# A change to a kernel

A Trainium2 kernel in Tile. Each change is traced through the code before it is run; then its result is given, and at the end why.

## The inputs

From the reference program:

~~~python
kernel_name = 'mk_perceiver_d1_seqx_r4_3a2d67'
~~~

The reference program's inputs, by name, type and shape:

~~~text
x: float32 [64, 64, 256]
ctx_1024: float32 [64, 256, 256]
L0_xattn_Wq: float32 [256, 256]
L0_xattn_bq: float32 [256]
L0_xattn_Wk: float32 [256, 256]
L0_xattn_bk: float32 [256]
L0_xattn_Wv: float32 [256, 256]
L0_xattn_bv: float32 [256]
L0_xattn_Wo: float32 [256, 256]
L0_xattn_bo: float32 [256]
L0_attn_w_qkv: float32 [256, 768]
L0_attn_b_qkv: float32 [768]
L0_attn_w_out: float32 [256, 256]
L0_attn_b_out: float32 [256]
L0_ffn_w_gate: float32 [1024, 256]
L0_ffn_w_up: float32 [1024, 256]
L0_ffn_w_down: float32 [256, 1024]
~~~

## The kernel

This version passes the check below.

~~~python
from contextlib import ExitStack
import concourse.bass as bass
import concourse.tile as tile
from concourse import mybir
from concourse._compat import with_exitstack
F32 = mybir.dt.float32
BF16 = mybir.dt.bfloat16
AF = mybir.ActivationFunctionType
ALU = mybir.AluOpType
AX = mybir.AxisListType
PSUM = bass.MemoryType.PSUM
P = 128
D = 256
H = 16
E = D // H
KC = D // P
NJ = P // (2 * E)
B = 64
T = 64
S = 256
SC = S // P
G = 8
NG = B // G
NT = G * T
NI = NT // P
FF = 1024
FC = FF // P
MAGIC = 12582912.0
NEG = -3.0e38
EPS = 1e-5
@with_exitstack
def tile_perceiver(ctx: ExitStack, tc: tile.TileContext, a: dict, out: bass.AP):
    nc = tc.nc
    order = ctx.enter_context(ExitStack())
    const = ctx.enter_context(tc.tile_pool(name="const", bufs=1))
    io = ctx.enter_context(tc.tile_pool(name="io", bufs=3))
    act = ctx.enter_context(tc.tile_pool(name="act", bufs=2))
    att = ctx.enter_context(tc.tile_pool(name="att", bufs=2))
    small = ctx.enter_context(tc.tile_pool(name="small", bufs=4))
    ps_sc = ctx.enter_context(tc.tile_pool(name="ps_sc", bufs=1, space=PSUM))
    ps_mm = ctx.enter_context(tc.tile_pool(name="ps_mm", bufs=4, space=PSUM))
    def mm_tile(name, dtype=F32):
        return ps_mm.tile([P, 512 if dtype == F32 else 1024], dtype, tag="mm", name=name)
    def constant(name, dtype=F32, eng=None):
        src = a[name]
        t = const.tile(list(src.shape), dtype, name=name)
        (eng or nc.scalar).dma_start(t, src)
        return t
    def load_x(g):
        t = io.tile([P, NI, D], F32, tag="x", name=f"x_{g}", bufs=4)
        nc.sync.dma_start(t, a["x"][g])
        return t
    def load_ctx(bp):
        t = io.tile([P, KC, 2 * S], F32, tag="cT", name=f"cT_{bp}", bufs=2)
        nc.sync.dma_start(t, a["ctx"][bp])
        return t
    cTs = {0: load_ctx(0)}
    wT = {n: constant("w" + n, eng=nc.sync) for n in "kv"}
    bkc = constant("bk_c")
    xs = {0: load_x(0)}
    ident = constant("ident")
    wT["q"] = constant("wq", eng=nc.sync)
    par = constant("par")
    qpar = constant("qpar")
    bqc, bqkc = constant("bq_c"), constant("bqk_c")
    bqc, bqkc = constant("bq_c"), constant("bqk_c")
    sel = constant("sel", BF16)
    cTs[1] = load_ctx(1)
    wT["o"] = constant("wo", eng=nc.sync)
    causal = constant("causal")
    bvc, bv2c = constant("bv_c"), constant("bv2_c")
    brow = att.tile([P, 2, D], F32, tag="PT", name="brow")
    for i, name in enumerate(("bo_r", "bo2_r")):
        nc.scalar.dma_start(brow[:, i, :], a[name])
    xs[1] = load_x(1)
    wqkv = constant("wqkv", eng=nc.sync)
    wout = constant("wout", eng=nc.sync)
    ident16 = const.tile([P, P], BF16, name="ident16")
    nc.vector.tensor_copy(ident16, ident)
    magic = const.tile([P, 1], F32, name="magic")
    nc.gpsimd.memset(magic, MAGIC)
    mhalf = const.tile([P, NI], F32, name="mhalf")
    nc.gpsimd.memset(mhalf, -0.5)
    ones = const.tile([P, P], F32, name="ones")
    nc.gpsimd.memset(ones, 1.0)
    def query_bias(col, name):
        t = const.tile([P, KC, 2], F32, name=name)
        for hg in range(KC):
            nc.vector.tensor_scalar(t[:, hg, :], qpar, col[:, hg:hg + 1], None, ALU.mult)
        return t
    bqm, bqm2 = query_bias(bqc, "bqm"), query_bias(bqkc, "bqm2")
    def out_bias(w, vcol, brow, name):
        rep = att.tile([P, KC, P], F32, tag="PS", name=f"rep_{name}")
        nc.vector.tensor_copy(rep, vcol.unsqueeze(2).to_broadcast([P, KC, P]))
        pm = mm_tile(f"ob_{name}")
        for kc in range(KC):
            nc.tensor.matmul(pm[:, 0:D], rep[:, kc, :], w[:, kc, :], start=(kc == 0),
                             stop=(kc == KC - 1))
        t = const.tile([P, D], F32, name=name)
        nc.vector.tensor_tensor(t, pm[:, 0:D], brow, ALU.add)
        return t
    msl = []
    for i in range(2):
        t = const.tile([P, NJ, 32], BF16, name=f"msl_{i}")
        nc.gpsimd.memset(t, 0.0)
        msl.append(t)
    def load_quantised(name, ni, no, eng):
        raw = att.tile([P, ni, no], F32, tag="PT", name=f"wffn_{name}")
        eng.dma_start(raw, a["w" + name])
        flat = raw.rearrange("p c d -> p (c d)")
        part = small.tile([P, 1], F32, tag="wpart", name=f"wpart_{name}")
        nc.vector.tensor_reduce(part, flat, AX.X, ALU.add, apply_absolute_value=True)
        total = mm_tile(f"wtotal_{name}")
        nc.tensor.matmul(total[:, 0:1], ones, part, start=True, stop=True)
        unit = const.tile([P, 1], F32, name=f"unit_{name}")
        nc.vector.tensor_scalar(unit, total[:, 0:1], 1.0 / (P * ni * no), EPS, ALU.mult, ALU.max)
        scale = small.tile([P, 1], F32, tag="wscale", name=f"wscale_{name}")
        nc.vector.reciprocal(scale, unit)
        nc.vector.tensor_scalar(flat, flat, scale, MAGIC, ALU.mult, ALU.add)
        nc.vector.tensor_scalar(flat, flat, MAGIC + 1.0, MAGIC - 1.0, ALU.min, ALU.max)
        t = const.tile([P, ni, no], BF16, name=f"wq_{name}")
        nc.gpsimd.tensor_scalar(t.rearrange("p c d -> p (c d)"), flat, MAGIC, None, ALU.subtract)
        return t, unit
    def ln_stats(src, name, mv, tiles):
        for i in tiles:
            st = small.tile([P, 6], F32, tag="st", name=f"st_{name}_{i}")
            nc.vector.bn_stats(st, src[:, i, :])
            nc.vector.bn_aggr(mv[:, i, :], st)
    def ln_rstd(mv, name):
        var = small.tile([P, NI], F32, tag="var", name=f"var_{name}")
        nc.gpsimd.tensor_scalar(var, mv[:, :, 1], EPS, None, ALU.add)
        y = small.tile([P, NI], F32, tag="rstd", name=f"rstd_{name}")
        nc.gpsimd.tensor_tensor(y, var, mhalf, ALU.pow)
        t = small.tile([P, NI], F32, tag="newton", name=f"newton_{name}")
        nc.gpsimd.tensor_tensor(t, y, y, ALU.mult)
        nc.gpsimd.tensor_tensor(t, t, var, ALU.mult)
        nc.gpsimd.tensor_scalar(t, t, -0.5, 1.5, ALU.mult, ALU.add)
        nc.gpsimd.tensor_tensor(y, y, t, ALU.mult)
        return y
    def ln_apply(src, mv, y, name):
        xn = act.tile([P, NI, D], F32, tag="xn", name=f"xn_{name}", bufs=2)
        for i in range(NI):
            nc.vector.tensor_scalar(xn[:, i, :], src[:, i, :], mv[:, i, 0:1], y[:, i:i + 1],
                                    ALU.subtract, ALU.mult)
        return xn
    def moments(name):
        return small.tile([P, NI, 2], F32, tag="mv", name=f"mv_{name}")
    def transposed(src, name, t, kc):
        pt = mm_tile(f"tp_{name}_{kc}")
        for i in range(NI):
            nc.tensor.transpose(pt[:, i * P:(i + 1) * P], src[:, i, kc * P:(kc + 1) * P], ident)
        nc.scalar.copy(t[:, kc, :], pt)
    def features(w, c0, src, name):
        pm = mm_tile(name)
        for kc in range(KC):
            nc.tensor.matmul(pm, w[:, kc, c0:c0 + P], src[:, kc, :], start=(kc == 0),
                             stop=(kc == KC - 1))
        return pm
    def queries(w, bias, xnT, name, qm, hg):
        pm = features(w, hg * P, xnT, f"q_{name}_{hg}")
        for h in range(2):
            nc.scalar.activation(qm[:, hg, :, h, :], pm.rearrange("p (b q) -> p b q", q=T),
                                 AF.Identity, bias=bias[:, hg, h:h + 1], scale=qpar[:, h:h + 1])
    def keys(w, c0, bias, src, name, kT, hg):
        pm = features(w, c0 + hg * P, src, f"k_{name}_{hg}")
        nc.scalar.activation(kT[:, hg, :], pm, AF.Identity, bias=bias)
    def values(w, c0, src, name, v, i0):
        pm = mm_tile(f"v_{name}_{i0}")
        for i in range(2):
            for kc in range(KC):
                nc.tensor.matmul(pm[:, i * D:(i + 1) * D],
                                 src[:, kc, (i0 + i) * P:(i0 + i + 1) * P],
                                 w[:, kc, c0:c0 + D], start=(kc == 0), stop=(kc == KC - 1))
        nc.scalar.copy(v[:, i0:i0 + 2, :], pm.rearrange("p (i d) -> p i d", d=D))
    def add_projected(w, yT, xg, name, i):
        pm = mm_tile(f"o_{name}_{i}")
        for kc in range(KC):
            nc.tensor.matmul(pm[:, 0:D], yT[:, kc, i * P:(i + 1) * P], w[:, kc, :], start=(kc == 0),
                             stop=(kc == KC - 1))
        later.append((0.5, lambda: nc.vector.tensor_tensor(xg[:, i, :], pm[:, 0:D], xg[:, i, :],
                                                           ALU.add)))
    def add_bias(xg, bias, i0):
        nc.gpsimd.tensor_tensor(xg[:, i0:i0 + 2, :], xg[:, i0:i0 + 2, :],
                                bias.unsqueeze(1).to_broadcast([P, 2, D]), ALU.add)
    def scores_max(n, qm, kT):
        sc = ps_sc.tile([P, NJ, 512], F32, tag="sc", name=f"sc_{n}")
        b, k0 = n % G, (n % 2) * S
        for hg in range(KC):
            for j in range(NJ):
                r = slice(2 * E * j, 2 * E * (j + 1))
                nc.tensor.matmul(sc[:, j, hg * S:(hg + 1) * S],
                                 qm[r, hg, b, :, :].rearrange("p h q -> p (h q)"),
                                 kT[r, hg, k0:k0 + S], start=True, stop=True)
        nm = small.tile([P, NJ, KC], F32, tag="nm", name=f"nm_{n}")
        nc.vector.tensor_reduce(nm, sc.rearrange("p j (c s) -> p j c s", s=S), AX.X, ALU.max,
                                negate=True)
        ms = msl[n % 2]
        nc.vector.tensor_copy(ms[:, :, 0:KC], nm)
        nc.vector.tensor_tensor(nm, nm, ms[:, :, 0:KC], ALU.subtract)
        nc.vector.tensor_copy(ms[:, :, KC:2 * KC], nm)
        nc.vector.tensor_tensor(ms[:, :, 2 * KC:3 * KC], nm, ms[:, :, KC:2 * KC], ALU.subtract)
        return ms
    def max_rows(n, ms):
        pt = mm_tile(f"mtp_{n}", BF16)
        nc.tensor.transpose(pt[:, 0:P], ms.rearrange("p j s -> p (j s)"), ident16)
        mT = small.tile([P, P], BF16, tag="mT", name=f"mT_{n}", bufs=2)
        nc.scalar.copy(mT, pt[:, 0:P])
        return mT
    def probabilities(n, qm, kT, mT):
        b, k0 = n % G, (n % 2) * S
        sc = ps_sc.tile([P, NJ, 512], F32, tag="sc", name=f"scT_{n}")
        for hg in range(KC):
            for j in range(NJ):
                r = slice(2 * E * j, 2 * E * (j + 1))
                nc.tensor.matmul(sc[:, j, hg * S:(hg + 1) * S], sel[r, hg, :],
                                 mT[r, :].unsqueeze(1).to_broadcast([2 * E, SC, P]),
                                 start=True, stop=False, skip_group_check=True)
            for c in range(SC):
                for j in range(NJ):
                    r = slice(2 * E * j, 2 * E * (j + 1))
                    o = hg * S + c * P
                    nc.tensor.matmul(sc[:, j, o:o + P], kT[r, hg, k0 + c * P:k0 + (c + 1) * P],
                                     qm[r, hg, b, :, :].rearrange("p h q -> p (h q)"),
                                     start=False, stop=True, skip_group_check=True)
        pT = att.tile([P, NJ, KC, SC, P], F32, tag="PT", name=f"PT_{n}")
        pS = att.tile([P, NJ, KC, P], F32, tag="PS", name=f"PS_{n}")
        for j in range(0, NJ, 2):
            nc.scalar.activation(pT[:, j:j + 2].rearrange("p j c k n -> p j (c k n)"), sc[:, j:j + 2, :],
                                 AF.Exp)
            nc.gpsimd.tensor_tensor(pS[:, j:j + 2], pT[:, j:j + 2, :, 0, :], pT[:, j:j + 2, :, 1, :],
                                    ALU.add)
        return pT, pS
    def cross_av(n, pT, pS, v, yT):
        av = mm_tile(f"av_{n}")
        for hg in range(KC):
            for c in range(SC):
                for j in range(NJ):
                    d0 = hg * P + 2 * E * j
                    nc.tensor.matmul(av[2 * E * j:2 * E * (j + 1), hg * P:(hg + 1) * P],
                                     v[:, (n % 2) * SC + c, d0:d0 + 2 * E], pT[:, j, hg, c, :],
                                     start=(c == 0), stop=(c == SC - 1))
        for hg in range(KC):
            for j in range(NJ):
                nc.tensor.matmul(av[2 * E * j:2 * E * (j + 1), D + hg * P:D + (hg + 1) * P],
                                 ones[:, 0:2 * E], pS[:, j, hg, :], start=True, stop=True)
        a4 = av.rearrange("p (c h q) -> p c h q", h=2, q=T)
        t = small.tile([P, 2 * KC, T], F32, tag="keep", name=f"keep_{n}", bufs=2)
        nc.scalar.activation(t, a4[:, :, 0, :], AF.Copy, scale=par[:, 0:1])
        later.append((1.4, lambda: cross_out(n, a4, t, yT)))
    def cross_out(n, a4, t, yT):
        nc.vector.scalar_tensor_tensor(t, a4[:, :, 1, :], par[:, 1:2], t, ALU.mult, ALU.add)
        nc.vector.reciprocal(t[:, KC:, :], t[:, KC:, :])
        b = n % G
        nc.vector.tensor_tensor(yT[:, :, b * T:(b + 1) * T], t[:, 0:KC, :], t[:, KC:, :], ALU.mult)
    def later_stats(src, name, mv, tiles):
        later.append((0.6 * len(tiles), lambda: ln_stats(src, name, mv, tiles)))
    def self_attention(g, xg, yTa):
        nm = f"s{g}"
        d, s, pTs = {}, {}, {}
        def add_cross(i):
            if not i:
                d["mv"] = moments(nm)
            add_projected(wT["o"], yTa, xg, f"a{g}", i)
            later_stats(xg, nm, d["mv"], (i,))
        def root():
            d["y"] = ln_rstd(d["mv"], nm)
        def norm():
            d["xn"] = ln_apply(xg, d["mv"], d["y"], nm)
        def turn(kc):
            if not kc:
                d["xnT"] = act.tile([P, KC, NT], F32, tag="xnT", name=f"xnT_{nm}")
            transposed(d["xn"], nm, d["xnT"], kc)
        def query(hg):
            if not hg:
                d["qm"] = act.tile([P, KC, G, 2, T], F32, tag="sqm", name=f"sqm_{g}", bufs=1)
            queries(wqkv, bqm2, d["xnT"], nm, d["qm"], hg)
        def key(hg):
            if not hg:
                d["kT"] = act.tile([P, KC, NT], F32, tag="skT", name=f"skT_{g}", bufs=1)
            keys(wqkv, D, bqkc[:, KC + hg:KC + hg + 1], d["xnT"], nm, d["kT"], hg)
        def value(i0):
            if not i0:
                d["v"] = act.tile([P, NI, D], F32, tag="sv", name=f"sv_{g}", bufs=1)
            values(wqkv, 2 * D, d["xnT"], nm, d["v"], i0)
        def scores(hg, j0):
            scs = [mm_tile(f"ssc_{g}_{hg}_{j0 + i}") for i in range(2)]
            for b in range(G):
                for h in range(2):
                    for i in range(2):
                        r = slice(2 * E * (j0 + i), 2 * E * (j0 + i + 1))
                        nc.tensor.matmul(scs[i][h * T:(h + 1) * T, b * T:(b + 1) * T],
                                         d["qm"][r, hg, b, h, :], d["kT"][r, hg, b * T:(b + 1) * T],
                                         start=True, stop=True)
            for i in range(2):
                later.append((1.4, lambda i=i: masked(hg, j0 + i, scs[i])))
        def masked(hg, j, sc):
            k = f"{nm}_{hg}_{j}"
            t = s[hg, j] = att.tile([P, G, T], F32, tag="s", name=f"s_{k}", bufs=4)
            nc.vector.tensor_tensor(t, sc.rearrange("p (b k) -> p b k", k=T),
                                    causal.unsqueeze(1).to_broadcast([P, G, T]), ALU.add)
            mx = small.tile([P, G], F32, tag="smax", name=f"smax_{k}")
            nc.vector.tensor_reduce(mx, t, AX.X, ALU.max)
            nc.gpsimd.tensor_tensor(t, t, mx.unsqueeze(2).to_broadcast([P, G, T]), ALU.subtract)
        def exps(hg, j0):
            for j in (j0, j0 + 1):
                nc.scalar.activation(s[hg, j], s[hg, j], AF.Exp)
        def normalise(hg, j0):
            for j in (j0, j0 + 1):
                later.append((0.85, lambda j=j: divided(hg, j)))
        def divided(hg, j):
            t = s[hg, j]
            tot = small.tile([P, G], F32, tag="stot", name=f"stot_{nm}_{hg}_{j}")
            nc.vector.reduce_sum(tot, t, axis=AX.X)
            nc.vector.reciprocal(tot, tot)
            nc.gpsimd.tensor_tensor(t, t, tot.unsqueeze(2).to_broadcast([P, G, T]), ALU.mult)
        def transpose(hg, j0):
            for j in (j0, j0 + 1):
                t = s.pop((hg, j))
                pt = mm_tile(f"stp_{g}_{hg}_{j}")
                for bp in range(G // 2):
                    nc.tensor.transpose(pt[:, bp * P:(bp + 1) * P],
                                        t[:, 2 * bp:2 * bp + 2, :].rearrange("p b k -> p (b k)"),
                                        ident)
                pT = pTs[hg, j] = att.tile([P, G // 2, P], F32, tag="spT", name=f"spT_{g}_{hg}_{j}",
                                           bufs=4)
                nc.scalar.copy(pT.rearrange("p b n -> p (b n)"), pt)
        def product(hg):
            if not hg:
                d["yT"] = act.tile([P, KC, NT], F32, tag="yT", name=f"yT_{nm}", bufs=3)
            av = [mm_tile(f"sav_{g}_{hg}_{bl}") for bl in range(2)]
            for bp in range(G // 2):
                for bl in range(2):
                    r = slice(bl * T, (bl + 1) * T)
                    for j in range(NJ):
                        d0 = hg * P + 2 * E * j
                        nc.tensor.matmul(av[bl][2 * E * j:2 * E * (j + 1), bp * P:(bp + 1) * P],
                                         d["v"][r, bp, d0:d0 + 2 * E], pTs[hg, j][r, bp, :], start=True,
                                         stop=True)
            for bl in range(2):
                a4 = av[bl].rearrange("p (bp h q) -> p bp h q", h=2, q=T)
                t = small.tile([P, G // 2, T], F32, tag="skeep", name=f"skeep_{g}_{hg}_{bl}", bufs=2)
                nc.scalar.activation(t, a4[:, :, 0, :], AF.Copy, scale=par[:, 0:1])
                later.append((0.5, lambda bl=bl, a4=a4, t=t: keep(hg, bl, a4, t)))
        def keep(hg, bl, a4, t):
            y4 = d["yT"][:, hg, :].rearrange("p (bp bl q) -> p bp bl q", bl=2, q=T)
            nc.vector.scalar_tensor_tensor(y4[:, :, bl, :], a4[:, :, 1, :], par[:, 1:2], t, ALU.mult,
                                           ALU.add)
        def add_self(i):
            if not i:
                mvs[g] = moments(f"f{g}")
            add_projected(wout, d["yT"], xg, nm, i)
            later_stats(xg, f"f{g}", mvs[g], (i,))
        def step(pe, lag, *calls):
            return pe, lag, lambda: [f(*k) for f, *k in calls]
        return [
            *(step(True, 1, (add_cross, i)) for i in range(NI)), step(False, 1, (root,)),
            step(False, 2, (norm,)), step(True, 1, (turn, 0)), step(True, 1, (turn, 1)),
            step(True, 1, (query, 0)),
            step(True, 1, (key, 0)), step(True, 1, (query, 1)), step(True, 1, (key, 1)),
            step(True, 1, (scores, 0, 0)), step(True, 1, (value, 0)), step(True, 1, (scores, 0, 2)),
            step(True, 1, (value, 2), (exps, 0, 0)), step(False, 1, (normalise, 0, 0), (exps, 0, 2)),
            step(True, 2, (transpose, 0, 0), (normalise, 0, 2)), step(True, 1, (scores, 1, 0)),
            step(True, 1, (transpose, 0, 2)), step(True, 1, (scores, 1, 2)),
            step(True, 1, (product, 0), (exps, 1, 0)), step(False, 1, (normalise, 1, 0), (exps, 1, 2)),
            step(True, 2, (transpose, 1, 0), (normalise, 1, 2)), step(False, 1, (add_bias, xg, bo2_r, 0)),
            step(True, 1, (transpose, 1, 2)), step(True, 1, (product, 1), (add_bias, xg, bo2_r, 2)),
            *(step(True, 1, (add_self, i)) for i in range(NI))]
    def row_scale(src, name):
        k = src.shape[1]
        amax = small.tile([P, k], F32, tag=f"amax{k}", name=f"amax_{name}")
        nc.vector.tensor_reduce(amax, src, AX.X, ALU.max, apply_absolute_value=True)
        nc.vector.tensor_scalar(amax, amax, EPS, None, ALU.max)
        scale = small.tile([P, k], F32, tag=f"qscale{k}", name=f"qscale_{name}")
        nc.vector.reciprocal(scale, amax)
        nc.vector.tensor_scalar(scale, scale, 127.0, None, ALU.mult)
        unit = small.tile([P, k], F32, tag=f"qunit{k}", name=f"qunit_{name}")
        nc.vector.tensor_scalar(unit, amax, 1.0 / 127.0, None, ALU.mult)
        return scale, unit
    def ffn(g, xg):
        nm = f"f{g}"
        d, h, hqs, units, scs = {}, {}, {}, {}, {}
        def root():
            d["mv"] = mvs.pop(g)
            d["y"] = ln_rstd(d["mv"], nm)
        def norm():
            d["xn"] = ln_apply(xg, d["mv"], d["y"], nm)
        def row_scales():
            later.append((2.3, scale_rows))
        def scale_rows():
            scale, unit = row_scale(d["xn"], f"x{g}")
            u = d["u"] = small.tile([P, 2, NI], F32, tag="units", name=f"units_{g}", bufs=2)
            nc.vector.tensor_scalar(u[:, 0, :], unit, g_unit, None, ALU.mult)
            nc.vector.tensor_scalar(u[:, 1, :], unit, u_unit, None, ALU.mult)
            for i in range(NI):
                nc.vector.tensor_scalar(d["xn"][:, i, :], d["xn"][:, i, :], scale[:, i:i + 1], MAGIC,
                                        ALU.mult, ALU.add)
        def round_rows():
            d["q"] = act.tile([P, NI, D], BF16, tag="q", name=f"q_{nm}", bufs=1)
            nc.vector.tensor_scalar(d["q"], d["xn"], MAGIC, 127.0, ALU.subtract, ALU.min)
        def turn_rows():
            pt = mm_tile(f"qtp_{nm}", BF16)
            for i in range(NI):
                for kc in range(KC):
                    o = (i * KC + kc) * P
                    nc.tensor.transpose(pt[:, o:o + P], d["q"][:, i, kc * P:(kc + 1) * P], ident16)
            qT = d["qT"] = act.tile([P, NI, KC, P], BF16, tag="qT", name=f"qT_{nm}", bufs=1)
            nc.scalar.copy(qT.rearrange("p i k n -> p (i k n)"), pt)
        def gate_up(i, n0):
            gate, up = mm_tile(f"gate_{nm}_{i}_{n0}"), mm_tile(f"up_{nm}_{i}_{n0}")
            for w, pm in ((wg, gate), (wu, up)):
                for kc in range(KC):
                    nc.tensor.matmul(pm, d["qT"][:, i, kc, :], w[:, kc, n0:n0 + 512],
                                     start=(kc == 0), stop=(kc == KC - 1))
            if not n0:
                h[i] = act.tile([P, 1, FF], F32, tag="h", name=f"h_{nm}_{i}")
            sl = act.tile([P, 512], F32, tag="silu", name=f"silu_{nm}_{i}_{n0}")
            nc.scalar.activation(sl, gate, AF.Silu, scale=d["u"][:, 0, i:i + 1])
            later.append((0.75, lambda: nc.vector.scalar_tensor_tensor(
                h[i][:, 0, n0:n0 + 512], up, d["u"][:, 1, i:i + 1], sl, ALU.mult, ALU.mult)))
        def scale_hidden(i):
            scs[i], units[i] = row_scale(h[i], f"h{nm}_{i}")
            nc.vector.tensor_tensor(units[i], units[i], d_unit, ALU.mult)
        def round_hidden(i):
            nc.scalar.activation(h[i], h[i], AF.Identity, scale=scs[i], bias=magic)
            later.append((0.8, lambda: subtract(i)))
        def subtract(i):
            hq = hqs[i] = act.tile([P, FF], BF16, tag="hq", name=f"hq_{nm}_{i}", bufs=1)
            nc.vector.tensor_scalar(hq, h[i][:, 0, :], MAGIC, 127.0, ALU.subtract, ALU.min)
        def turn_hidden(i):
            pt = mm_tile(f"hqtp_{nm}_{i}", BF16)
            for k in range(FC):
                nc.tensor.transpose(pt[:, k * P:(k + 1) * P], hqs[i][:, k * P:(k + 1) * P], ident16)
            t = hqs[i] = act.tile([P, FC, P], BF16, tag="hqT", name=f"hqT_{nm}_{i}")
            nc.scalar.copy(t.rearrange("p k n -> p (k n)"), pt)
        def down(i):
            pm = mm_tile(f"down_{nm}_{i}")
            for k in range(FC):
                nc.tensor.matmul(pm[:, 0:D], hqs[i][:, k, :], wd[:, k, :], start=(k == 0),
                                 stop=(k == FC - 1))
            later.append((0.5, lambda: nc.vector.scalar_tensor_tensor(
                xg[:, i, :], pm[:, 0:D], units[i], xg[:, i, :], ALU.mult, ALU.add)))
        def first_half(i):
            if i >= 2 and i - 2 < NI:
                round_hidden(i - 2)
            if i < NI:
                gate_up(i, 0)
            if i >= 3:
                down(i - 3)
        def second_half(i):
            if i < NI:
                gate_up(i, 512)
            if 0 < i <= NI:
                later.append((2.1, lambda: scale_hidden(i - 1)))
            if i >= 2:
                turn_hidden(i - 2)
        def store():
            nc.gpsimd.dma_start(out[g], xg)
        steps = [(False, 1, root), (False, 2, norm), (False, 1, row_scales), (False, 2, round_rows),
                 (True, 1, turn_rows)]
        for i in range(NI + 3):
            steps.append((True, 1, lambda i=i: first_half(i)))
            if i < NI + 2:
                steps.append((True, 1, lambda i=i: second_half(i)))
        return steps + [(False, 1, store)]
    LEFT = 4
    streams = [[], []]
    count = [1, 1]
    ready = [0, 0]
    place = [0]
    later = []
    owner = [None]
    def flush(us=1e9):
        while later and us > 0:
            t, f = later.pop(0)
            us -= t
            f()
    def run(k):
        if any(o == k for o in owner[1:]):
            flush()
            del owner[1:]
        _, _, f = streams[k].pop(0)
        had = len(later)
        f()
        if len(later) > had:
            owner.append(k)
        if streams[k]:
            ready[k] = place[0] + streams[k][0][1]
    def fill():
        place[0] += 1
        able = [k for k in range(2) if len(streams[k]) > LEFT * k and ready[k] <= place[0]]
        for k in list(able):
            if not streams[k][0][0]:
                run(k)
                if not streams[k] or ready[k] > place[0] or not streams[k][0][0]:
                    able.remove(k)
        if able:
            run(max(able, key=lambda k: (not k and len(streams[0]) > count[0] - NI,
                                         len(streams[k]) / count[k] - 0.25 * k)))
    def finish(k):
        flush()
        while streams[k]:
            run(k)
            flush()
    def begin(k, steps):
        if not streams[k]:
            ready[k] = place[0]
        streams[k] += steps
        count[k] = len(steps)
    mvs = {}
    qms, kTs, vs, yTs = {}, {}, {}, {}
    def prepare(g):
        nm = f"a{g}"
        mv = moments(nm)
        for i0 in range(0, NI, 2):
            later_stats(xs[g], nm, mv, (i0, i0 + 1))
        yield
        y = ln_rstd(mv, nm)
        yield
        xn = ln_apply(xs[g], mv, y, nm)
        yield
        xnT = act.tile([P, KC, NT], F32, tag="xnT", name=f"xnT_{nm}")
        for kc in range(KC):
            transposed(xn, nm, xnT, kc)
        qms[g] = act.tile([P, KC, G, 2, T], F32, tag="qm", name=f"qm_{g}")
        yTs[g] = act.tile([P, KC, NT], F32, tag="yT", name=f"yT_a{g}", bufs=3)
        yield
        for hg in range(KC):
            queries(wT["q"], bqm, xnT, nm, qms[g], hg)
            if g:
                add_bias(xs[g], bo_r, 2 * hg)
            yield
    def project(bp, half):
        if half == 0:
            kTs[bp] = att.tile([P, KC, 2 * S], F32, tag="kT", name=f"kT_{bp}")
        if half < 2:
            keys(wT["k"], 0, bkc[:, half:half + 1], cTs[bp], f"a{bp}", kTs[bp], half)
        if half == 2:
            vs[bp] = att.tile([P, 2 * SC, D], F32, tag="v", name=f"v_{bp}")
        if half >= 2:
            values(wT["v"], 0, cTs[bp], f"a{bp}", vs[bp], 2 * (half - 2))
        if half == 3 and bp + 2 < B // 2:
            cTs[bp + 2] = load_ctx(bp + 2)
    order.enter_context(tc.manual_schedule(engines={
        mybir.EngineType.PE, mybir.EngineType.Activation, mybir.EngineType.DVE,
        mybir.EngineType.Pool}))
    first = prepare(0)
    for _ in range(3):
        next(first)
        flush()
    for half in range(4):
        project(0, half)
    for _ in first:
        pass
    ms = scores_max(0, qms[0], kTs[0])
    bo_r = out_bias(wT["o"], bvc, brow[:, 0, :], "bo_r1")
    ahead = iter(())
    for n in range(B):
        g, b, bp = n // G, n % G, n // 2
        mT = max_rows(n, ms)
        flush()
        if b == 0 and g:
            finish(0)
            begin(0, self_attention(g - 1, xs[g - 1], yTs[g - 1]))
            if g > 1:
                begin(1, ffn(g - 2, xs[g - 2]))
        fill()
        if b == 2:
            next(ahead, None)
        flush()
        pT, pS = probabilities(n, qms[g], kTs[bp], mT)
        fill()
        flush()
        if bp + 1 < B // 2:
            project(bp + 1, 2 * (n % 2))
        fill()
        flush()
        if n + 1 < B:
            ms = scores_max(n + 1, qms[(n + 1) // G], kTs[(n + 1) // 2])
        cross_av(n, pT, pS, vs[bp], yTs[g])
        next(ahead, None)
        fill()
        if bp + 1 < B // 2:
            project(bp + 1, 2 * (n % 2) + 1)
        fill()
        if b == 1 and g + 1 < NG:
            if g > 2:
                while len(streams[1]) > count[1]:
                    run(1)
            if g:
                xs[g + 1] = load_x(g + 1)
            ahead = prepare(g + 1)
        if n == 0:
            bo2_r = out_bias(wout, bv2c, brow[:, 1, :], "bo_r2")
        elif n == 1:
            for i0 in range(0, NI, 2):
                add_bias(xs[0], bo_r, i0)
        elif n == 2:
            wg, g_unit = load_quantised("gate", KC, FF, nc.sync)
        elif n == 4:
            wu, u_unit = load_quantised("up", KC, FF, nc.sync)
        elif n == 6:
            wd, d_unit = load_quantised("down", FC, D, nc.sync)
    finish(0)
    begin(0, self_attention(NG - 1, xs[NG - 1], yTs[NG - 1]))
    begin(1, ffn(NG - 2, xs[NG - 2]))
    while streams[0]:
        fill()
        flush()
    begin(1, ffn(NG - 1, xs[NG - 1]))
    finish(1)
    order.close()
def _layouts(inputs):
    import ml_dtypes
    import numpy as np
    def f(name):
        return np.asarray(inputs[name], dtype=np.float32)
    def tiles(w):
        return w.reshape(w.shape[0] // P, P, w.shape[1]).transpose(1, 0, 2)
    def column(v):
        return v.reshape(-1, P).T
    def row(v):
        return np.broadcast_to(v, (P, v.shape[0]))
    bqkv = f("L0_attn_b_qkv")
    first = (np.arange(P) // E) % 2 == 0
    par = np.stack([first, ~first], 1).astype(np.float32)
    slot = np.arange(P) % 32
    sel = np.stack([(slot < 3 * KC) & (slot % KC == hg) for hg in range(KC)], 1)
    q = np.arange(P) % T
    r = {
        "x": f("x").reshape(NG, NI, P, D).transpose(0, 2, 1, 3),
        "ctx": f("ctx_1024").reshape(B // 2, 2 * S, KC, P).transpose(0, 3, 2, 1),
        "ident": np.eye(P, dtype=np.float32),
        "par": par,
        "qpar": par * E ** -0.5,
        "sel": np.broadcast_to(sel[:, :, None], (P, KC, P)).astype(ml_dtypes.bfloat16),
        "causal": np.where(np.arange(T)[None, :] <= q[:, None], 0.0, NEG).astype(np.float32),
        "bq_c": column(f("L0_xattn_bq")), "bk_c": column(f("L0_xattn_bk")),
        "bv_c": column(f("L0_xattn_bv")), "bo_r": row(f("L0_xattn_bo")),
        "bqk_c": column(bqkv[:2 * D]), "bv2_c": column(bqkv[2 * D:]),
        "bo2_r": row(f("L0_attn_b_out")),
        "wqkv": tiles(f("L0_attn_w_qkv")), "wout": tiles(f("L0_attn_w_out")),
        "wgate": tiles(f("L0_ffn_w_gate").T), "wup": tiles(f("L0_ffn_w_up").T),
        "wdown": tiles(f("L0_ffn_w_down").T),
    }
    for n in "qkvo":
        r["w" + n] = tiles(f("L0_xattn_W" + n).T)
    return {k: np.ascontiguousarray(v) for k, v in r.items()}
def kernel(**inputs):
    import concourse.bacc as _bacc
    import concourse.tile as _tile
    from concourse import mybir as _mybir
    from concourse.bass_utils import run_bass_kernel_spmd as _run
    nc = _bacc.Bacc("TRN2", target_bir_lowering=False, num_devices=1)
    arrays, args = {}, {}
    for name, arr in _layouts(inputs).items():
        arrays[f"in_{name}_dram"] = arr
        args[name] = nc.dram_tensor(f"in_{name}_dram", arr.shape, _mybir.dt.from_np(arr.dtype),
                                    kind="ExternalInput").ap()
    out = nc.dram_tensor("out_0_dram", (NG, P, NI, D), F32, kind="ExternalOutput").ap()
    with _tile.TileContext(nc) as tc:
        tile_perceiver(tc, args, out)
    r = _run(nc, [arrays], core_ids=[0])
    got = r.results[0]["out_0_dram"].reshape(NG, P, NI, D)
    return got.transpose(0, 2, 1, 3).reshape(B, T, D)
~~~

## The check

Each version is built for the chip and then run in the instruction-level simulator with its race detector on. The run must end, and the outputs must be finite and agree with the reference within bounds. A version can fail by a data race, a semaphore race, a deadlock, NaN or inf, wrong values, a read of memory that it has not written, or a refusal by the build. The simulator fills memory that was never written with NaN and refuses most reads of bytes that still belong to an earlier tile. Tile gives a tile its slot at its first write; tiles of one tag take their slots in the order in which the code first writes them, while other ready work may be reordered; a deadlock over slots is found when the kernel is built.

## Change 1, to the kernel above

~~~diff
--- before.py
+++ after.py
@@ -177,8 +177,7 @@
         for kc in range(KC):
             nc.tensor.matmul(pm[:, 0:D], yT[:, kc, i * P:(i + 1) * P], w[:, kc, :], start=(kc == 0),
                              stop=(kc == KC - 1))
-        later.append((0.5, lambda: nc.vector.tensor_tensor(xg[:, i, :], pm[:, 0:D], xg[:, i, :],
-                                                           ALU.add)))
+        leave(0, lambda: nc.vector.tensor_tensor(xg[:, i, :], pm[:, 0:D], xg[:, i, :], ALU.add))
     def add_bias(xg, bias, i0):
         nc.gpsimd.tensor_tensor(xg[:, i0:i0 + 2, :], xg[:, i0:i0 + 2, :],
                                 bias.unsqueeze(1).to_broadcast([P, 2, D]), ALU.add)
@@ -246,14 +245,14 @@
         a4 = av.rearrange("p (c h q) -> p c h q", h=2, q=T)
         t = small.tile([P, 2 * KC, T], F32, tag="keep", name=f"keep_{n}", bufs=2)
         nc.scalar.activation(t, a4[:, :, 0, :], AF.Copy, scale=par[:, 0:1])
-        later.append((1.4, lambda: cross_out(n, a4, t, yT)))
+        leave(1, lambda: cross_out(n, a4, t, yT))
     def cross_out(n, a4, t, yT):
         nc.vector.scalar_tensor_tensor(t, a4[:, :, 1, :], par[:, 1:2], t, ALU.mult, ALU.add)
         nc.vector.reciprocal(t[:, KC:, :], t[:, KC:, :])
         b = n % G
         nc.vector.tensor_tensor(yT[:, :, b * T:(b + 1) * T], t[:, 0:KC, :], t[:, KC:, :], ALU.mult)
     def later_stats(src, name, mv, tiles):
-        later.append((0.6 * len(tiles), lambda: ln_stats(src, name, mv, tiles)))
+        leave(0, lambda: ln_stats(src, name, mv, tiles))
     def self_attention(g, xg, yTa):
         nm = f"s{g}"
         d, s, pTs = {}, {}, {}
@@ -292,7 +291,7 @@
                                          d["qm"][r, hg, b, h, :], d["kT"][r, hg, b * T:(b + 1) * T],
                                          start=True, stop=True)
             for i in range(2):
-                later.append((1.4, lambda i=i: masked(hg, j0 + i, scs[i])))
+                leave(0, lambda i=i: masked(hg, j0 + i, scs[i]))
         def masked(hg, j, sc):
             k = f"{nm}_{hg}_{j}"
             t = s[hg, j] = att.tile([P, G, T], F32, tag="s", name=f"s_{k}", bufs=4)
@@ -306,7 +305,7 @@
                 nc.scalar.activation(s[hg, j], s[hg, j], AF.Exp)
         def normalise(hg, j0):
             for j in (j0, j0 + 1):
-                later.append((0.85, lambda j=j: divided(hg, j)))
+                leave(1, lambda j=j: divided(hg, j))
         def divided(hg, j):
             t = s[hg, j]
             tot = small.tile([P, G], F32, tag="stot", name=f"stot_{nm}_{hg}_{j}")
@@ -340,7 +339,7 @@
                 a4 = av[bl].rearrange("p (bp h q) -> p bp h q", h=2, q=T)
                 t = small.tile([P, G // 2, T], F32, tag="skeep", name=f"skeep_{g}_{hg}_{bl}", bufs=2)
                 nc.scalar.activation(t, a4[:, :, 0, :], AF.Copy, scale=par[:, 0:1])
-                later.append((0.5, lambda bl=bl, a4=a4, t=t: keep(hg, bl, a4, t)))
+                leave(1, lambda bl=bl, a4=a4, t=t: keep(hg, bl, a4, t))
         def keep(hg, bl, a4, t):
             y4 = d["yT"][:, hg, :].rearrange("p (bp bl q) -> p bp bl q", bl=2, q=T)
             nc.vector.scalar_tensor_tensor(y4[:, :, bl, :], a4[:, :, 1, :], par[:, 1:2], t, ALU.mult,
@@ -359,11 +358,11 @@
             step(True, 1, (key, 0)), step(True, 1, (query, 1)), step(True, 1, (key, 1)),
             step(True, 1, (scores, 0, 0)), step(True, 1, (value, 0)), step(True, 1, (scores, 0, 2)),
             step(True, 1, (value, 2), (exps, 0, 0)), step(False, 1, (normalise, 0, 0), (exps, 0, 2)),
-            step(True, 2, (transpose, 0, 0), (normalise, 0, 2)), step(True, 1, (scores, 1, 0)),
-            step(True, 1, (transpose, 0, 2)), step(True, 1, (scores, 1, 2)),
+            step(True, 3, (transpose, 0, 0), (normalise, 0, 2)), step(True, 1, (scores, 1, 0)),
+            step(True, 2, (transpose, 0, 2)), step(True, 1, (scores, 1, 2)),
             step(True, 1, (product, 0), (exps, 1, 0)), step(False, 1, (normalise, 1, 0), (exps, 1, 2)),
-            step(True, 2, (transpose, 1, 0), (normalise, 1, 2)), step(False, 1, (add_bias, xg, bo2_r, 0)),
-            step(True, 1, (transpose, 1, 2)), step(True, 1, (product, 1), (add_bias, xg, bo2_r, 2)),
+            step(True, 3, (transpose, 1, 0), (normalise, 1, 2)), step(False, 1, (add_bias, xg, bo2_r, 0)),
+            step(True, 2, (transpose, 1, 2)), step(True, 1, (product, 1), (add_bias, xg, bo2_r, 2)),
             *(step(True, 1, (add_self, i)) for i in range(NI))]
     def row_scale(src, name):
         k = src.shape[1]
@@ -385,7 +384,7 @@
         def norm():
             d["xn"] = ln_apply(xg, d["mv"], d["y"], nm)
         def row_scales():
-            later.append((2.3, scale_rows))
+            leave(0, scale_rows)
         def scale_rows():
             scale, unit = row_scale(d["xn"], f"x{g}")
             u = d["u"] = small.tile([P, 2, NI], F32, tag="units", name=f"units_{g}", bufs=2)
@@ -415,14 +414,13 @@
                 h[i] = act.tile([P, 1, FF], F32, tag="h", name=f"h_{nm}_{i}")
             sl = act.tile([P, 512], F32, tag="silu", name=f"silu_{nm}_{i}_{n0}")
             nc.scalar.activation(sl, gate, AF.Silu, scale=d["u"][:, 0, i:i + 1])
-            later.append((0.75, lambda: nc.vector.scalar_tensor_tensor(
-                h[i][:, 0, n0:n0 + 512], up, d["u"][:, 1, i:i + 1], sl, ALU.mult, ALU.mult)))
+            leave(1, lambda: nc.vector.scalar_tensor_tensor(
+                h[i][:, 0, n0:n0 + 512], up, d["u"][:, 1, i:i + 1], sl, ALU.mult, ALU.mult))
         def scale_hidden(i):
             scs[i], units[i] = row_scale(h[i], f"h{nm}_{i}")
             nc.vector.tensor_tensor(units[i], units[i], d_unit, ALU.mult)
-        def round_hidden(i):
+        def scale_up(i):
             nc.scalar.activation(h[i], h[i], AF.Identity, scale=scs[i], bias=magic)
-            later.append((0.8, lambda: subtract(i)))
         def subtract(i):
             hq = hqs[i] = act.tile([P, FF], BF16, tag="hq", name=f"hq_{nm}_{i}", bufs=1)
             nc.vector.tensor_scalar(hq, h[i][:, 0, :], MAGIC, 127.0, ALU.subtract, ALU.min)
@@ -437,30 +435,30 @@
             for k in range(FC):
                 nc.tensor.matmul(pm[:, 0:D], hqs[i][:, k, :], wd[:, k, :], start=(k == 0),
                                  stop=(k == FC - 1))
-            later.append((0.5, lambda: nc.vector.scalar_tensor_tensor(
-                xg[:, i, :], pm[:, 0:D], units[i], xg[:, i, :], ALU.mult, ALU.add)))
+            leave(0, lambda: nc.vector.scalar_tensor_tensor(
+                xg[:, i, :], pm[:, 0:D], units[i], xg[:, i, :], ALU.mult, ALU.add))
         def first_half(i):
+            if i >= 3:
+                turn_hidden(i - 3)
             if i >= 2 and i - 2 < NI:
-                round_hidden(i - 2)
+                scale_up(i - 2)
             if i < NI:
                 gate_up(i, 0)
-            if i >= 3:
-                down(i - 3)
         def second_half(i):
             if i < NI:
                 gate_up(i, 512)
+            if i >= 3:
+                down(i - 3)
+            if i >= 2 and i - 2 < NI:
+                leave(0, lambda: subtract(i - 2))
             if 0 < i <= NI:
-                later.append((2.1, lambda: scale_hidden(i - 1)))
-            if i >= 2:
-                turn_hidden(i - 2)
+                leave(0, lambda: scale_hidden(i - 1))
         def store():
             nc.gpsimd.dma_start(out[g], xg)
         steps = [(False, 1, root), (False, 2, norm), (False, 1, row_scales), (False, 2, round_rows),
                  (True, 1, turn_rows)]
         for i in range(NI + 3):
-            steps.append((True, 1, lambda i=i: first_half(i)))
-            if i < NI + 2:
-                steps.append((True, 1, lambda i=i: second_half(i)))
+            steps += [(True, 1, lambda i=i: first_half(i)), (True, 1, lambda i=i: second_half(i))]
         return steps + [(False, 1, store)]
     LEFT = 4
     streams = [[], []]
@@ -469,24 +467,25 @@
     place = [0]
     later = []
     owner = [None]
-    def flush(us=1e9):
-        while later and us > 0:
-            t, f = later.pop(0)
-            us -= t
+    def leave(delay, f):
+        later.append((place[0] + delay, owner[0], f))
+    def flush(whose=None):
+        go = [e for e in later if whose == "all" or e[0] <= place[0] or (whose is not None and
+                                                                        e[1] == whose)]
+        later[:] = [e for e in later if e not in go]
+        for _, _, f in go:
             f()
     def run(k):
-        if any(o == k for o in owner[1:]):
-            flush()
-            del owner[1:]
+        flush(k)
+        owner[0] = k
         _, _, f = streams[k].pop(0)
-        had = len(later)
         f()
-        if len(later) > had:
-            owner.append(k)
+        owner[0] = None
         if streams[k]:
             ready[k] = place[0] + streams[k][0][1]
     def fill():
         place[0] += 1
+        flush()
         able = [k for k in range(2) if len(streams[k]) > LEFT * k and ready[k] <= place[0]]
         for k in list(able):
             if not streams[k][0][0]:
@@ -497,10 +496,10 @@
             run(max(able, key=lambda k: (not k and len(streams[0]) > count[0] - NI,
                                          len(streams[k]) / count[k] - 0.25 * k)))
     def finish(k):
-        flush()
+        flush("all")
         while streams[k]:
             run(k)
-            flush()
+            flush("all")
     def begin(k, steps):
         if not streams[k]:
             ready[k] = place[0]
@@ -511,8 +510,7 @@
     def prepare(g):
         nm = f"a{g}"
         mv = moments(nm)
-        for i0 in range(0, NI, 2):
-            later_stats(xs[g], nm, mv, (i0, i0 + 1))
+        ln_stats(xs[g], nm, mv, range(NI))
         yield
         y = ln_rstd(mv, nm)
         yield
@@ -579,6 +577,7 @@
         cross_av(n, pT, pS, vs[bp], yTs[g])
         next(ahead, None)
         fill()
+        flush()
         if bp + 1 < B // 2:
             project(bp + 1, 2 * (n % 2) + 1)
         fill()
~~~

### Trace

1. The diff, in order.
 - `add_projected`, `cross_av`, `later_stats`, `scores`, `normalise`, `product`: `later.append((us, f))` becomes `leave(delay, f)`, with delay 0 or 1. PSUM tag "mm" (4 banks) and tags "keep", "skeep", "s" have readers among these closures.
 - `self_attention` steps: the lags of four `transpose` steps rise by one.
 - `ffn`: `row_scales`, `gate_up` and `down` use `leave`. `round_hidden` is split into `scale_up` (ACT) and `subtract` (DVE). `first_half` and `second_half` are rearranged, and there is one more step. Tags "h", "hq", "hqT", "silu".
 - `leave`, `flush`, `run`, `fill`, `finish`: due-by-place queue with an owner.
 - `prepare`: `ln_stats` is emitted at once over all `NI` tiles.
 - Main loop: one extra `flush()` after the fourth `fill()` argument point, before the second `project`.

2. Queue mechanics. `leave` stores `(place[0] + delay, owner[0], f)`. A bare `flush()` emits entries with due place at most `place[0]`. `flush(k)` also emits everything owned by stream k, and `flush("all")` empties the list. `run(k)` begins with `flush(k)`, so every closure a step left is emitted before the next step of the same stream. Is stream 0 lost because 0 is falsy? The test is `whose is not None`, so 0 works. Entries from `cross_av` have owner `None` and delay 1, and the next `fill()` increments `place[0]` and flushes them. No closure calls `leave` itself, so rebuilding `later` before calling them drops nothing.

3. Does `prepare` read x too early? `xs[g+1] = load_x(g+1)` precedes `prepare(g + 1)`, and the first `next(ahead)` comes at b == 2. For g = 0, `xs[0]` and `xs[1]` are loaded in the prologue. `ln_stats` writes `mv` for tiles 0..3 before the following `ln_rstd`, so that read is covered.

4. PSUM tag "mm", 4 banks. Does a deferred reader hold a bank across a cycle? Take `product` run by the third `fill`: `sav0`, `sav1` are left with delay 1, then `cross_av` writes `av`, and at b == 4 `prepare` writes `tp0`, `tp1`. The fifth tile may have to take the bank of `sav0`, whose last reader is the DVE `keep`, emitted at the next `fill`. Between them `prepare` puts only PE transposes and ACT copies, and `keep` waits on an ACT copy already issued. PE may then wait on DVE, but DVE does not wait on those transposes, so no cycle is formed. `gate_up` at the same place holds only `up`, which is lighter; `gate` is read by the Silu at once.

5. Attention tiles. Tag "s" has 4 slots. `masked(1, 0)` needs the slots that `transpose(0, 0)` reads last, and that step stands before `scores(1, 0)`. `transpose(0, 2)` likewise stands before `scores(1, 2)`. `divided` for a pair is emitted by `flush(0)` no later than the start of the next step, hence before its `transpose`. The longer lags only postpone steps; `finish(0)` still drains the stream.

6. Now `ffn`, whose tile `h[i] = act.tile([P, 1, FF], F32, tag="h", ...)` has no `bufs`, so it takes the pool's `bufs=2`. `h[2]` therefore needs the slot of `h[0]`. `h[i]` is first written by the DVE closure of `gate_up(i, 0)`, `scalar_tensor_tensor(h[i][:, 0, n0:n0 + 512], ...)`.

7. Emission order by hand.
 - `first_half(0)`, `second_half(0)`: both halves of `h[0]`; the second is emitted at the latest when `first_half(1)` runs.
 - `first_half(1)`, `second_half(1)`: `h[1]`; then `leave(0, scale_hidden(0))`.
 - `first_half(2)`: `flush(1)` has emitted `scale_hidden(0)`. `turn_hidden` is not called as i < 3. `scale_up(0)` puts the ACT operation on `h[0]`, in place. `gate_up(2, 0)` leaves the DVE write of `h[2]` with delay 1.
 - `second_half(2)`: `run(1)` first does `flush(1)`, or an earlier `fill` has already flushed. Either way the DVE write of `h[2]` is emitted before this body starts. The body then does `gate_up(2, 512)` and only then `leave(0, lambda: subtract(i - 2))`, that is `subtract(0)`.
 
 So DVE carries: write `h[2]` first half, and afterwards `subtract(0)`, which reads `h[0][:, 0, :]`.

8. Does anything release `h[0]` before the write of `h[2]`? Its accessors are the two `gate_up(0, ...)` writes, the reduction in `scale_hidden(0)`, `scale_up(0)` and `subtract(0)`. The last is a read, and it sits behind the `h[2]` write on the same engine. The `h[2]` write waits for the slot of `h[0]`; that slot waits for `subtract(0)`; `subtract(0)` is queued behind the write. This is a cycle on one engine.

9. Could reordering rescue it? `order.enter_context(tc.manual_schedule(engines={... DVE ...}))` lists DVE and stays open until `order.close()`, so DVE is placed in written order. The Trainium skill also gives the VectorE queue as strict FIFO, so hardware would not swap the two either. In the version before, `round_hidden(0)` left `subtract(0)` ahead of the `gate_up(2, 0)` closure in `first_half(2)`, so the read of `h[0]` came first; the split moved it one half-step too late.

10. Is the step reached? `ffn(0)` is begun at n = 16 (g = 2, `begin(1, ffn(g - 2, ...))`), and its steps are run by `fill`, or by the `while len(streams[1]) > count[1]: run(1)` loop at the latest. Every `ffn(g)` has the same order, so no schedule of fills avoids it: `flush(1)` at the start of `run(1)` fixes it.

11. Remaining places. `hq` has one slot: `subtract(0)` writes it, and `turn_hidden(0)` reads it in `first_half(3)`, before `subtract(1)` is left in `second_half(3)`. `units[0]` is used by the closure of `down(0)`, emitted before `scale_hidden(2)`, with 4 slots. The store at the end is preceded by `flush(1)`, which emits the last `down` addition. These close.

12. Weighing: PSUM holding and the queue's ownership come out clean. The single fault is the two-slot "h" ring, with `h[2]` written before the last read of `h[0]` on an engine held in written order. It is certain for the first `ffn`, and a slot cycle is found at build. The forecast is a deadlock; the remaining doubt is that the text of `manual_schedule` is not printed.

Verdict before the run: it deadlocks (chance of passing: 7 in 100).

### Result

The version deadlocked.

~~~text
DeadlockException: Deadlock detected!
Tile x_4_4118 (needed by I-4119, InstDMACopy from kernel.py::51) is waiting for a slot of tag 'x' of pool 'io' (bufs=4); all of that tag's slots are held by x_0_84, x_1_117, x_2_1328, x_3_2635.
Tile cT_13_3454 (needed by I-3455, InstDMACopy from kernel.py::55) is waiting for a slot of tag 'cT' of pool 'io' (bufs=2); all of that tag's slots are held by cT_11_2627, cT_12_2991.
Tile h_f0_2_3337 (needed by I-3355, InstTensorScalarPtr from kernel.py::417) is waiting for a slot of tag 'h' of pool 'act' (bufs=2); all of that tag's slots are held by h_f0_0_2915, h_f0_1_3000.
If the tiles on a line above must be live at the same time, raise bufs= for their tag or give some of them another tag.
  line 659, in kernel: with _tile.TileContext(nc) as tc:
~~~

## Trying a fix

Steps 7 to 9 found this: `h_f0_2_3337` wants one of the 2 slots of `h` held by `h_f0_0_2915` and `h_f0_1_3000`. A repair can emit `subtract(i - 2)` before that write; moving it needs no third 4 KiB slot. The `x` and `cT` lines likely follow.

~~~diff
--- before.py
+++ after.py
@@ -443,4 +443,5 @@
             if i >= 2 and i - 2 < NI:
                 scale_up(i - 2)
+                leave(0, lambda: subtract(i - 2))
             if i < NI:
                 gate_up(i, 0)
@@ -450,6 +451,4 @@
             if i >= 3:
                 down(i - 3)
-            if i >= 2 and i - 2 < NI:
-                leave(0, lambda: subtract(i - 2))
             if 0 < i <= NI:
                 leave(0, lambda: scale_hidden(i - 1))
~~~

`subtract(0)` now enters `later` before the closure of `gate_up(2, 0)`, with the same owner and an earlier due place, so every flush emits it first and `h[0]` is released. `turn_hidden(i - 3)` still precedes it in the same body, so the single `hq` slot closes too. No tile or byte is added. The risk is a second cycle that the first one hid, most likely over the four "mm" banks; none shows in the code. Chance of passing: 87 in 100.

The patched version passed the check.

The run confirms that moving `subtract(i - 2)` ahead of `gate_up(i, 0)` cures the cycle with two "h" slots, and no second deadlock over the "mm" banks showed. The `x` and `cT` waits went with it although their code was not touched, so neither needed a repair of its own. The patched version was not run on a chip. The patch gives up the half-step between `scale_up` and `subtract`; the rest of the change stays. Moving the read was not the only repair: with a third `h` slot, `h[3]` would be the first tile to need the slot of `h[0]`, and `flush(1)` emits `subtract(0)` before that write. That costs 4 KiB more per partition and was not tried.

## Why change 1 failed

A tile's slot is free only after the last use of the tile that held it. Where that use and the first write of the tile that takes the slot are on one engine placed in written order, the use has to be emitted first. The rule comes from the tile request and the engine list of `manual_schedule`, together with the message. In the passing kernel `round_hidden(0)` appended the subtraction before `gate_up(2, 0)` appended its write, and the queue was emptied from the front.

On a chip. The build stops while the instructions are being ordered, so no program exists and nothing reaches a chip.

The trace in hindsight. The forecast was right, by the right cause. Steps 6 to 9 decided it, and they hold. Step 12's open doubt about `manual_schedule` is answered only in effect: the message reports the slot wait, and moving the read ahead of the write ended it. The trace named no second fault, and the runs showed none. The patched version, which leaves the queue's functions as changed, passed.

To carry over. When a change moves deferred work on an engine held in written order, count each tag's slots and find the last use of the tile being replaced and the first write of the tile that takes its slot. If both are on that engine, the use has to be emitted first; if they are on different engines, check that the waits between them close no cycle, as step 4 does.
